# A change to a kernel

A Trainium2 kernel in Tile for eight cores. Each change is traced through the code before it is run; then its result is given, and at the end why.

## The inputs

From the reference program:

~~~python
kernel_name = 'mk_adaln_ffn_d1_seqx_r2_4e4282'
~~~

The reference program's inputs, by name, type and shape, before any split over the cores:

~~~text
x: bfloat16 [8, 512, 512]
cond_256: bfloat16 [8, 128]
L0_cond_q_right: bfloat16 [4, 128]
L0_cond_spectral_gate: bfloat16 [1, 1, 1, 128]
L0_ffn_gate_w: bfloat16 [8, 512]
L0_ffn_w1: bfloat16 [8, 512, 512]
L0_ffn_w2: bfloat16 [8, 512, 512]
~~~

## The kernel

This version passes the check below.

~~~python
import numpy as np
import ml_dtypes
from concourse import mybir, bass
import concourse.tile as tile
from concourse.libnrt import PhysicalAddress, logical_to_physical_core_id, get_dma_mask_from_physical
AF = mybir.ActivationFunctionType
ALU = mybir.AluOpType
AX = mybir.AxisListType
BF = mybir.dt.bfloat16
F32 = mybir.dt.float32
def input_shard_spec():
    ax = ("core_a", "core_b", "hbm")
    return {"x": (ax, None, None), "L0_ffn_w1": (ax, None, None), "L0_ffn_w2": (ax, None, None)}
def _consts():
    p = np.arange(128)
    perm = np.zeros((128, 45), np.float32)
    Lt = [[(0, 1), (1, -1), (2, -1), (3, -1)], [(1, 1), (0, 1), (3, -1), (2, 1)],
          [(2, 1), (3, 1), (0, 1), (1, -1)], [(3, 1), (2, -1), (1, 1), (0, 1)]]
    Rt = [[(0, 1), (1, 1), (2, 1), (3, 1)], [(1, -1), (0, 1), (3, -1), (2, 1)],
          [(2, -1), (3, 1), (0, 1), (1, -1)], [(3, -1), (2, -1), (1, 1), (0, 1)]]
    for i in range(4):
        for k in range(4):
            q, s = Lt[i][k]
            perm[q, i * 4 + k] = s
    for k in range(4):
        for j in range(4):
            q, s = Rt[k][j]
            perm[8 + q, 16 + j * 4 + k] = s
    perm[12, 32] = 1
    for r in range(8):
        perm[r, 33 + r] = 1
    for r in range(4):
        perm[8 + r, 41 + r] = 1
    ident = np.eye(128)
    U = (p[:, None] < p[None, :]).astype(np.float32)
    ones = np.ones((128, 128))
    iota = np.broadcast_to((np.arange(64) - 128.0).reshape(1, 4, 1, 16), (128, 4, 8, 16)).reshape(128, 512)
    gmask = (p[:, None] // 16 == np.arange(8)[None, :]).astype(np.float32)
    e8 = np.arange(8)
    th = np.where(e8[None, :] < e8[:, None], 0.0, np.where(e8[None, :] > e8[:, None], 1.2e-38, 3e38))
    th = np.broadcast_to(th.astype(np.float32).reshape(1, 64), (128, 64))
    ca = np.concatenate([ident, perm], 1).astype(ml_dtypes.bfloat16)
    cb = np.concatenate([U, ones, U - 1, iota, gmask], 1).astype(ml_dtypes.bfloat16)
    sel = (p[:, None] % 16 == p[None, :] % 16).astype(np.float32)
    o = np.arange(2)
    kk = (p[:, None] // 16) * 2 + o[None, :] + 1
    steps = np.concatenate([kk * (16.0 ** -i) for i in range(1, 7)], 1)
    rk8 = np.broadcast_to(-(np.arange(8) + 1.0).reshape(1, 8), (128, 8))
    iqf = -128.0 + 16 * np.arange(4)[None, :] + p[:, None] % 16
    cf = np.concatenate([th, sel, gmask, steps, rk8, iqf, -193 - iqf], 1).astype(np.float32)
    return ca, cb, cf
def kernel(tc, ins, outs):
    nc = tc.nc
    out = outs[0]
    can, cbn, cfn = _consts()
    cad = nc.inline_tensor(np.ascontiguousarray(can), name="cad")
    cbd = nc.inline_tensor(np.ascontiguousarray(cbn), name="cbd")
    cfd = nc.inline_tensor(np.ascontiguousarray(cfn), name="cfd")
    x, w1, w2 = ins["x"], ins["L0_ffn_w1"], ins["L0_ffn_w2"]
    V, A, P, T = nc.vector, nc.scalar, nc.gpsimd, nc.tensor
    with tc.sbuf_pool(name="sb", bufs=1) as sb, tc.sbuf_pool(name="rot", bufs=2) as rot2, \
            tc.psum_pool(name="tp", bufs=2) as ptp, tc.psum_pool(name="mm", bufs=4) as pmm, \
            tc.psum_pool(name="sm", bufs=2) as psm:
        xs = sb.tile([128, 4, 512], BF, name="xs")
        w1s = sb.tile([128, 4, 512], BF, name="w1s")
        w2s = sb.tile([128, 4, 512], BF, name="w2s")
        S = sb.tile([13, 128], BF, name="S")
        gw = sb.tile([8, 512], BF, name="gw")
        ca = sb.tile(list(can.shape), BF, name="ca")
        cb = sb.tile(list(cbn.shape), BF, name="cb")
        cf = sb.tile(list(cfn.shape), F32, name="cf")
        eps = sb.tile([128, 1], F32, name="eps")
        mhalf = sb.tile([128, 2], F32, name="mhalf")
        P.memset(mhalf[:], -0.5)
        dum = sb.tile([128, 1], F32, name="dum")
        V.memset(eps[:], 1e-8)
        xv = x[0].rearrange("(t p) d -> p t d", p=128)
        A.dma_start(out=ca[:], in_=cad[:, :])
        A.dma_start(out=S[12:13, :], in_=ins["L0_cond_spectral_gate"][0, 0, :, :])
        A.activation(dum[:], eps[:], AF.Exp)
        P.dma_start(out=gw[:], in_=ins["L0_ffn_gate_w"][:, :])
        nc.sync.dma_start(out=xs[:, 0:2, :], in_=xv[:, 0:2, :])
        nc.sync.dma_start(out=S[0:8, :], in_=ins["cond_256"][:, :])
        nc.sync.dma_start(out=S[8:12, :], in_=ins["L0_cond_q_right"][:, :])
        nc.sync.dma_start(out=xs[:, 2:4, :], in_=xv[:, 2:4, :])
        nc.sync.dma_start(out=w1s[:], in_=w1[0].rearrange("(t p) d -> p t d", p=128))
        nc.sync.dma_start(out=cf[:], in_=cfd[:, :])
        nc.sync.dma_start(out=cb[:], in_=cbd[:, :])
        nc.sync.dma_start(out=w2s[:], in_=w2[0].rearrange("(t p) d -> p t d", p=128))
        ident, perm = ca[:, 0:128], ca[:, 128:173]
        U, ones, Um1 = (cb[:, k * 128:(k + 1) * 128] for k in range(3))
        iota, gmask = cb[:, 384:896], cb[:, 896:904]
        th, sel, gmf, steps, rk8 = cf[:, 0:64], cf[:, 64:192], cf[:, 192:200], cf[:, 200:212], cf[:, 212:220]
        iq = [cf[:, 220:224], cf[:, 224:228]]
        wu = sb.tile([128, 512], BF, name="wu")
        V.memset(wu[:], 0.0)
        wT1 = sb.tile([128, 4, 512], BF, name="wT1")
        wT2 = sb.tile([128, 4, 512], BF, name="wT2")
        w1r = sb.tile([128, 4, 512], BF, name="w1r")
        D = sb.tile([128, 4, 4, 128], BF, name="D")
        NG = (4, 3)
        iotar = sb.tile([128, 512], BF, name="iotar")
        xga = [sb.tile([128, 8, 4, NG[k], 16], BF, name=f"xga{k}") for k in range(2)]
        xgr = [sb.tile([128, 8, 4, NG[k], 16], BF, name=f"xgr{k}") for k in range(2)]
        Ra = sb.tile([128, 8, 4], F32, name="Ra")
        kpm = sb.tile([128, 8, 4], BF, name="kpm")
        Ka = sb.tile([128, 8, 4], BF, name="Ka")
        Yb = [sb.tile([128, NG[q // 2], 256], BF, name=f"Yb{q}") for q in range(4)]
        rec = [sb.tile([128, 8, 256], BF, name=f"rec{k}") for k in range(8)]
        ob = [sb.tile([128, 256], BF, name=f"ob{k}") for k in range(8)]
        def warm(n):
            w_ = pmm.tile([128, 512], F32, name="wps", tag="mm")
            for _ in range(n):
                T.matmul(w_[:], lhsT=wu[:, 0:128], rhs=wu[:], start=True, stop=True)
        def wtrans(src, dst, m, eng):
            ps = ptp.tile([128, 4, 2, 128], BF, name="ps", tag="tp")
            for u in range(2):
                for j in range(4):
                    T.transpose(ps[:, j, u, :], src[:, m + u, j * 128:(j + 1) * 128], ident)
            return lambda j2: eng(out=dst[:, j2 * 2:j2 * 2 + 2, m * 128:(m + 2) * 128], in_=ps[:, j2 * 2:j2 * 2 + 2, :, :].rearrange("p j u c -> p j (u c)"))
        ET = mybir.EngineType
        with tc.collective(replica_groups=[list(range(8))], shared_outs=[t[:] for t in xgr + [Ra, Ka] + Yb + rec], sems=16) as cc:
          with tc.manual_schedule(engines={ET.PE, ET.DVE, ET.Activation, ET.Pool}):
            warm(6)
            xT = sb.tile([128, 4, 512], BF, name="xT")
            def xtrans(t):
                ps = ptp.tile([128, 4, 128], BF, name="ps", tag="tp")
                for j in range(4):
                    T.transpose(ps[:, j, :], xs[:, t, j * 128:(j + 1) * 128], ident)
                A.copy(out=xT[:, :, t * 128:(t + 1) * 128], in_=ps[:])
            xtrans(0)
            pp = psm.tile([128, 45], F32, name="pp", tag="sm")
            T.matmul(pp[:], lhsT=S[:], rhs=perm[0:13, :], start=True, stop=True)
            gp = psm.tile([128, 4, 8], BF, name="gp", tag="sm")
            for i in range(4):
                T.transpose(gp[:, i, :], gw[:, i * 128:(i + 1) * 128], ident[0:8, 0:8])
            xtrans(1)
            xtrans(2)
            xtrans(3)
            warm(1)
            pr = sb.tile([128, 45], F32, name="pr")
            V.tensor_copy(out=pr[:], in_=pp[:])
            sq = sb.tile([128, 12], F32, name="sq")
            nn = sb.tile([128, 2], F32, name="nn")
            V.scalar_tensor_tensor(sq[:, 0:8], pr[:, 33:41], 1.0, pr[:, 33:41], op0=ALU.mult, op1=ALU.mult, accum_out=nn[:, 0:1])
            V.scalar_tensor_tensor(sq[:, 8:12], pr[:, 41:45], 1.0, pr[:, 41:45], op0=ALU.mult, op1=ALU.mult, accum_out=nn[:, 1:2])
            mp = sb.tile([128, 4, 4, 4], F32, name="mp")
            V.tensor_tensor(mp[:], pr[:, 0:16].rearrange("p (i k) -> p i k", i=4).unsqueeze(2).to_broadcast([128, 4, 4, 4]),
                            pr[:, 16:32].rearrange("p (j k) -> p j k", j=4).unsqueeze(1).to_broadcast([128, 4, 4, 4]), op=ALU.mult)
            gt = sb.tile([128, 4, 8], F32, name="gt")
            V.tensor_copy(out=gt[:], in_=gp[:])
            sn = sb.tile([128, 2], F32, name="sn")
            P.tensor_scalar(sn[:], nn[:], 1e-8, None, op0=ALU.add)
            rn = sb.tile([128, 2], F32, name="rn")
            P.tensor_tensor(rn[:], sn[:], mhalf[:], op=ALU.pow)
            M = sb.tile([128, 4, 4], F32, name="M")
            V.tensor_reduce(out=M[:], in_=mp[:], axis=AX.X, op=ALU.add)
            G = sb.tile([128, 4, 8], F32, name="G")
            gm = sb.tile([128, 4, 8, 4], F32, name="gm")
            V.tensor_tensor(gm[:], M[:].rearrange("p i j -> p j i").unsqueeze(2).to_broadcast([128, 4, 8, 4]),
                            gt[:].rearrange("p i e -> p e i").unsqueeze(1).to_broadcast([128, 4, 8, 4]), op=ALU.mult)
            V.tensor_reduce(out=G[:], in_=gm[:], axis=AX.X, op=ALU.add)
            sc = sb.tile([128, 1], F32, name="sc")
            V.scalar_tensor_tensor(sc[:], rn[:, 0:1], rn[:, 1:2], pr[:, 32:33], op0=ALU.mult, op1=ALU.mult)
            G3 = sb.tile([128, 4, 3, 8], BF, name="G3")
            V.tensor_scalar(G3[:, :, 0, :], G[:], sc[:], None, op0=ALU.mult)
            Ms = sb.tile([128, 4, 4], F32, name="Ms")
            V.tensor_scalar(Ms[:], M[:], sc[:], None, op0=ALU.mult)
            G1 = sb.tile([128, 4, 8], F32, name="G1")
            V.scalar_tensor_tensor(G1[:], G[:], sc[:], G3[:, :, 0, :], op0=ALU.mult, op1=ALU.subtract)
            V.tensor_copy(out=G3[:, :, 1, :], in_=G1[:])
            V.tensor_tensor(G3[:, :, 2, :], G1[:], G3[:, :, 1, :], op=ALU.subtract)
            for i in range(4):
                V.tensor_scalar(D[:, 0, i, :], ident, Ms[:, i, 0:1], None, op0=ALU.mult)
            for j in range(1, 4):
                P.tensor_tensor(D[:, j, :, :], ident.unsqueeze(1).to_broadcast([128, 4, 128]), Ms[:, :, j].unsqueeze(2).to_broadcast([128, 4, 128]), op=ALU.mult)
            P.tensor_scalar(iotar[:], iota, -1.0, -193.0, op0=ALU.mult, op1=ALU.add)
            w1a_ev = wtrans(w1s, wT1, 0, A.copy)
            w1a_ev(0)
            w1a_ev(1)
            lph = []
            for h in range(2):
                lp = psm.tile([128, 2, 24], F32, name="lp", tag="sm")
                lph.append(lp)
                for u in range(2):
                    for j in range(4):
                        T.matmul(lp[:, u, :], lhsT=xT[:, j, (2 * h + u) * 128:(2 * h + u + 1) * 128], rhs=G3[:, j, :, :].rearrange("p a e -> p (a e)"), start=(j == 0), stop=(j == 3))
            B2, E8 = [128, 2, 8], [128, 2, 8, 8]
            hv = range(2)
            def tl(nm, shape, dt=F32):
                return [sb.tile(shape, dt, name=f"{nm}{h}") for h in hv]
            lg, mx, dl, d2, bf, cx, cs, s9 = (tl(n, sh) for n, sh in (
                ("lg", B2), ("mx", [128, 2]), ("dl", B2), ("d2", E8), ("bf", E8), ("cx", E8), ("cs", B2), ("s9", [128, 2])))
            F4 = [128, 4, 8]
            ex, rk, pb, Q, am, asg = (sb.tile(F4, F32 if n != "asg" else BF, name=n) for n in ("ex", "rk", "pb", "Q", "am", "asg"))
            ri = sb.tile([128, 4], F32, name="ri")
            sm = sb.tile([128, 4], F32, name="smx")
            Rm = sb.tile([128, 8, 4], F32, name="Rm")
            O = sb.tile([128, 4, 4, 8, 16], BF, name="O")
            thv = th.rearrange("p (a b) -> p a b", a=8).unsqueeze(1).to_broadcast(E8)
            po, pmx = [None] * 2, tl("pmx", [128, 2, 8, 16], BF)
            def hs(h):
                return slice(2 * h, 2 * h + 2)
            def f_lg(h):
                V.tensor_reduce(out=lg[h][:], in_=lph[h][:].rearrange("p t (a e) -> p t e a", a=3), axis=AX.X, op=ALU.add)
            def f_mx(h):
                V.tensor_reduce(out=mx[h][:], in_=lg[h][:], axis=AX.X, op=ALU.max)
            def f_dl(h):
                V.tensor_tensor(dl[h][:], lg[h][:], mx[h][:].unsqueeze(2).to_broadcast(B2), op=ALU.subtract)
                A.activation(ex[:, hs(h), :], dl[h][:], AF.Exp)
            def f_d2(h):
                V.tensor_tensor(d2[h][:], lg[h][:].unsqueeze(2).to_broadcast(E8), lg[h][:].unsqueeze(3).to_broadcast(E8), op=ALU.subtract)
            def f_bf(h):
                V.tensor_tensor(bf[h][:], d2[h][:], thv, op=ALU.is_ge)
            def f_sm(h):
                V.tensor_reduce(out=sm[:, hs(h)], in_=ex[:, hs(h), :], axis=AX.X, op=ALU.add)
            def f_s9(h):
                V.tensor_scalar(s9[h][:], sm[:, hs(h)], 0.9, None, op0=ALU.mult)
            def f_cx(h):
                V.tensor_tensor(cx[h][:], bf[h][:], ex[:, hs(h), :].unsqueeze(2).to_broadcast(E8), op=ALU.mult)
            def f_cs(h):
                V.tensor_reduce(out=cs[h][:], in_=cx[h][:], axis=AX.X, op=ALU.add)
            def f_asg(h):
                V.tensor_tensor(asg[:, hs(h), :], cs[h][:], s9[h][:].unsqueeze(2).to_broadcast(B2), op=ALU.is_lt)
            def f_po(h):
                p_ = psm.tile([128, 2, 8], F32, name="po", tag="sm")
                po[h] = p_
                T.matmul(p_[:, 0, :], lhsT=U, rhs=asg[:, 2 * h, :], start=True, stop=True)
                T.matmul(p_[:, 1, :], lhsT=U, rhs=asg[:, 2 * h + 1, :], start=True, stop=False)
                T.matmul(p_[:, 1, :], lhsT=ones, rhs=asg[:, 2 * h, :], start=False, stop=True)
            def f_rk(h):
                V.tensor_reduce(out=rk[:, hs(h), :], in_=bf[h][:], axis=AX.X, op=ALU.add)
            def f_pmx(h):
                V.scalar_tensor_tensor(pmx[h][:].rearrange("p t e q -> p (t e) q"), asg[:, hs(h), :].rearrange("p t e -> p (t e)").unsqueeze(2).to_broadcast([128, 16, 16]), -128.0,
                                       po[h][:].rearrange("p t e -> p (t e)").unsqueeze(2).to_broadcast([128, 16, 16]), op0=ALU.mult, op1=ALU.add)
            def f_O(t, a, b):
                tab = (iotar[:] if t > 1 else iota).rearrange("p (g f) -> p g f", g=4)
                V.tensor_tensor(O[:, t, a:b, :, :].rearrange("p g e q -> p g (e q)"), tab[:, a:b, :],
                                pmx[t // 2][:, t % 2, :, :].rearrange("p e q -> p (e q)").unsqueeze(1).to_broadcast([128, b - a, 128]), op=ALU.is_equal)
            w1b_ev = wtrans(w1s, wT1, 2, A.copy)
            w1b_ev(0)
            for f, h in ((f_lg, 0), (f_lg, 1), (f_mx, 0), (f_d2, 0), (f_dl, 0), (f_mx, 1), (f_bf, 0), (f_dl, 1), (f_d2, 1), (f_cx, 0), (f_sm, 0)):
                f(h)
            w1b_ev(1)
            clock = [0]
            def run(*gens, events=()):
                events = events if isinstance(events, list) else list(events)
                for g_ in gens:
                    for dur, fn in g_:
                        while events and events[0][0] <= clock[0]:
                            events.pop(0)[1]()
                        fn()
                        clock[0] += dur
            psr = {}
            def rot_half(j, f):
                if j not in psr:
                    pr_ = pmm.tile([128, 512], F32, name="mmr", tag="mm")
                    psr[j] = pr_
                def mmf(i):
                    T.matmul(psr[j][:, f * 256:(f + 1) * 256], lhsT=D[:, j, i, :], rhs=wT1[:, i, f * 256:(f + 1) * 256], start=(i == 0), stop=(i == 3))
                for i in range(4):
                    yield 131, lambda i=i: mmf(i)
                if f == 1:
                    A.copy(out=w1r[:, j, :], in_=psr[j][:])
            def ev_po0():
                for f, h in ((f_bf, 1), (f_cs, 0), (f_s9, 0), (f_cx, 1), (f_asg, 0), (f_sm, 1), (f_cs, 1), (f_s9, 1)):
                    f(h)
                f_po(0)
            def ev_po1():
                f_rk(0)
                f_asg(1)
                V.reciprocal(ri[:], sm[:])
                f_rk(1)
                f_po(1)
                P.tensor_tensor(pb[:], ex[:], ri[:].unsqueeze(2).to_broadcast(F4), op=ALU.mult)
                P.tensor_scalar(am[:], asg[:], 1e9, -1e9, op0=ALU.mult, op1=ALU.add)
                f_pmx(0)
                V.scalar_tensor_tensor(Q[:], rk[:], 1.0, pb[:], op0=ALU.add, op1=ALU.subtract)
                V.tensor_tensor(Rm[:].rearrange("p e t -> p t e"), am[:], Q[:], op=ALU.subtract)
                cc.remote_dma_broadcast_einops(Ra[:], Rm[:], remote_sem=cc.sems[2], rearrange="R p S t -> S p R t")
                cc.wait_inc(cc.sems[2], 16, acquire=[Ra[:]])
                f_O(1, 0, 4)
                f_O(0, 0, 3)
                f_pmx(1)
                f_O(3, 0, 1)
            events = [(9500, ev_po0), (10400, ev_po1)]
            clock[0] = 7800
            run(*(rot_half(j, f) for j, f in ((0, 0), (1, 0), (2, 0), (0, 1), (1, 1), (3, 0), (2, 1), (3, 1))), events=events)
            def gmm(ps, lo, hi, t, a, b, j, first, last):
                T.matmul(ps[:, lo:hi, :, :], lhsT=xs[:, t, j * 128:(j + 1) * 128], rhs=O[:, t, a:b, :, :], start=first, stop=last)
            gps = {}
            def gather0a():
                for j in range(4):
                    gps[j] = pmm.tile([128, 4, 8, 16], F32, name="mmg", tag="mm")
                    yield 250, lambda j=j: gmm(gps[j], 0, 4, 1, 0, 4, j, True, False)
                    yield 190, lambda j=j: gmm(gps[j], 0, 3, 0, 0, 3, j, False, False)
            def gather0b(engs):
                for j in range(4):
                    yield 70, lambda j=j: gmm(gps[j], 3, 4, 3, 0, 1, j, False, True)
                    engs[j](out=xga[0][:, :, j, :, :].rearrange("c e g q -> c g e q"), in_=gps[j][:])
            def gather1(engs):
                for j in range(4):
                    ps = pmm.tile([128, 3, 8, 16], F32, name="mmg", tag="mm")
                    yield 190, lambda: gmm(ps, 0, 3, 2, 1, 4, j, True, False)
                    yield 190, lambda: gmm(ps, 0, 3, 3, 1, 4, j, False, True)
                    engs[j](out=xga[1][:, :, j, :, :].rearrange("c e g q -> c g e q"), in_=ps[:])
                gsend(1)
            def gsend(k):
                cc.remote_dma_broadcast_einops(xgr[k][:].rearrange("c s j g q -> c s (j g q)"), xga[k][:].rearrange("c s j g q -> c s (j g q)"), remote_sem=cc.sems[k], rearrange="R p S f -> S p R f")
                cc.wait_inc(cc.sems[k], 16, acquire=[xgr[k][:]])
            def w2t(m):
                def go():
                    ev = wtrans(w2s, wT2, m, A.copy)
                    ev(0)
                    ev(1)
                yield 500, go
            hT = [sb.tile([128, 4, NG[k], 8, 16], BF, name=f"hT{k}") for k in range(2)]
            def w1_half(k):
                for m in range(4):
                    ph = pmm.tile([128, 8, NG[k], 16], F32, name="mmh", tag="mm")
                    def mmf(j):
                        T.matmul(ph[:], lhsT=w1r[:, j, m * 128:(m + 1) * 128], rhs=xgr[k][:, :, j, :, :].rearrange("c s g q -> c s (g q)"), start=(j == 0), stop=(j == 3))
                    for j in range(4):
                        yield 66 * NG[k], lambda j=j: mmf(j)
                    A.activation(hT[k][:, m, :, :, :].rearrange("f g s q -> f s g q"), ph[:], AF.Gelu)
            def w2_piece(k, dq, engs):
                q = 2 * k + dq
                Ys = rot2.tile([128, NG[k], 256], BF, name=f"Ys{k}")
                for g2 in range(2):
                    ng_ = min(2, NG[k] - 2 * g2)
                    py = pmm.tile([128, 2, 256], F32, name="mmy", tag="mm")
                    def mmf(g1, f):
                        T.matmul(py[:, g1, :], lhsT=hT[k][:, f, g2 * 2 + g1, :, :].rearrange("f s q -> f (s q)"), rhs=wT2[:, f, dq * 256:(dq + 1) * 256], start=(f == 0), stop=(f == 3))
                    for g1 in range(ng_):
                        for f in range(4):
                            yield 131, lambda g1=g1, f=f: mmf(g1, f)
                    engs[g2](out=Ys[:, g2 * 2:g2 * 2 + ng_, :], in_=py[:, 0:ng_, :])
                cc.remote_dma_broadcast_einops(Yb[q][:], Ys[:], remote_sem=cc.sems[4 + q], rearrange="R (S p) g f -> S (R p) g f")
                cc.wait_inc(cc.sems[4 + q], 16, acquire=[Yb[q][:]])
            PT = sb.tile([128, 4, 4, 128], BF, name="PT")
            posS = sb.tile([128, 4, 128], BF, name="posS")
            srep = sb.tile([128, 4, 128], BF, name="srep")
            scr = sb.tile([128, 4, 8, 16], BF, name="scr")
            GR = ((0, 3), (0, 4), (1, 4), (0, 4))
            def posrep():
                ps = ptp.tile([128, 4, 128], BF, name="pst", tag="tp")
                def mmf():
                    for t in range(4):
                        T.transpose(ps[:, t, :], pmx[t // 2][:, t % 2, :, :].rearrange("p e q -> p (e q)"), ident)
                yield 300, mmf
                A.copy(out=posS[:], in_=ps[:])
            def f_pt0(h, g):
                t0 = 2 * h
                if (h, g) in ((0, 3), (1, 0)):
                    t0 += 1
                V.tensor_scalar(PT[:, t0:2 * h + 2, g, :], posS[:, t0:2 * h + 2, :], iq[h][:, g:g + 1], None, op0=ALU.is_equal)
            fills = [(h, g) for h in range(2) for g in range(4)]
            def sreps(h):
                hs_ = slice(2 * h, 2 * h + 2)
                V.tensor_tensor(scr[:, hs_, :, :], pb[:, hs_, :].unsqueeze(3).to_broadcast([128, 2, 8, 16]),
                                Ka[:].rearrange("p e t -> p t e")[:, hs_, :].unsqueeze(3).to_broadcast([128, 2, 8, 16]), op=ALU.mult)
                ps = ptp.tile([128, 2, 128], BF, name="psr", tag="tp")
                def mmf():
                    for u in range(2):
                        T.transpose(ps[:, u, :], scr[:, 2 * h + u, :, :].rearrange("p e q -> p (e q)"), ident)
                yield 140, mmf
                A.copy(out=srep[:, 2 * h:2 * h + 2, :], in_=ps[:])
                for t in (2 * h, 2 * h + 1):
                    a, b = GR[t]
                    V.tensor_tensor(PT[:, t, a:b, :], PT[:, t, a:b, :], srep[:, t, :].unsqueeze(1).to_broadcast([128, b - a, 128]), op=ALU.mult)
            def scatter(k, dq, u):
                q = 2 * k + dq
                t = 2 * k + u
                po2 = pmm.tile([128, 256], F32, name="mmo", tag="mm")
                if k == 0:
                    L = [(g, Yb[dq][:, g, :]) for g in range(3 + u)]
                else:
                    L = [(0, Yb[dq][:, 3, :])] * u + [(g, Yb[q][:, g - 1, :]) for g in range(1, 4)]
                def mmf():
                    for i, (g, yv) in enumerate(L):
                        T.matmul(po2[:], lhsT=PT[:, t, g, :], rhs=yv, start=(i == 0), stop=(i == len(L) - 1))
                yield 131 * len(L), mmf
                V.tensor_tensor(ob[2 * q + u][:], po2[:], xs[:, t, dq * 256:(dq + 1) * 256], op=ALU.add)
            def p2p(ks):
                for arm in tc.SwitchCoreId([mybir.EngineType.Pool], n=128):
                    me = arm.logical
                    r = me % 8
                    sphys = int(arm) % 128
                    dphys = logical_to_physical_core_id(me - r, arm.node_id_4) % 128
                    pa = PhysicalAddress.from_phys(dphys, node_id=arm.node_id_4)
                    if r != 0:
                        mask = get_dma_mask_from_physical(sphys, dphys)
                        for k in ks:
                            cc.remote_dma(rec[k][:, r, :], ob[k][:], remote_sem=cc.sems[8 + k], pid=pa.pnc, routing_id=pa.rid, dma_engine_mask=mask)
                    else:
                        n = sum(bin(get_dma_mask_from_physical(logical_to_physical_core_id(me + q, arm.node_id_4) % 128, sphys)).count('1') for q in range(1, 8))
                        for k in ks:
                            cc.wait_inc(cc.sems[8 + k], n, acquire=[rec[k][:]])
            sst = {}
            def ev_a0():
                Rf = Ra[:].rearrange("p s t -> p (s t)")
                gA = sb.tile([128, 8, 32], BF, name="gA")
                V.tensor_tensor(gA[:], Rf.unsqueeze(1).to_broadcast([128, 8, 32]), rk8.unsqueeze(2).to_broadcast([128, 8, 32]), op=ALU.is_ge)
                cA = sb.tile([128, 8], BF, name="cA")
                with nc.allow_low_precision(reason='integers up to 32'):
                    V.tensor_reduce(out=cA[:], in_=gA[:], axis=AX.X, op=ALU.add)
                sst["cA"] = cA
            def ev_a():
                Rf = Ra[:].rearrange("p s t -> p (s t)")
                tA = psm.tile([128, 8], F32, name="tA", tag="sm")
                T.matmul(tA[:], lhsT=ones, rhs=sst["cA"][:], start=True, stop=True)
                nA = sb.tile([128, 1], F32, name="nA")
                jA = sb.tile([128, 8], F32, name="jA")
                V.tensor_scalar(jA[:], tA[:], 511.5, 0.0, op0=ALU.is_lt, op1=ALU.add, accum_out=nA[:])
                rA = sb.tile([128, 1], F32, name="rA")
                V.tensor_scalar(rA[:], nA[:], 1.0, None, op0=ALU.add)
                Rk = sb.tile([128, 8, 32], F32, name="Rk")
                V.scalar_tensor_tensor(Rk[:], Rf.unsqueeze(1).to_broadcast([128, 8, 32]), rA[:], gmf.unsqueeze(2).to_broadcast([128, 8, 32]), op0=ALU.add, op1=ALU.mult)
                Ru = sb.tile([128, 32], F32, name="Ru")
                V.tensor_scalar(Ru[:], Rf, rA[:], None, op0=ALU.add)
                sst.update(Rk=Rk, Ru=Ru)
                sst["rp"] = ptp.tile([128, 256], F32, name="rp", tag="tp")
            def ev_rp():
                rp = sst["rp"]
                T.matmul(rp[:], lhsT=sel, rhs=sst["Rk"][:].rearrange("p a s -> p (a s)"), start=True, stop=True)
                base = sb.tile([128, 7], F32, name="base")
                V.memset(base[:, 0:1], 0.0)
                sst.update(Rr=rp, base=base, thr=steps[:, 0:2])
                counts(0)
            def counts(it):
                cnt = rot2.tile([128, 2], BF, name="cnt")
                junk = rot2.tile([128, 2, 256], BF, name="junk")
                for o in range(2):
                    V.tensor_scalar(junk[:, o, :], sst["Rr"][:], sst["thr"][:, o:o + 1], 0.0, op0=ALU.is_ge, op1=ALU.add, accum_out=cnt[:, o:o + 1])
                sst["cnt"] = cnt
                if it < 5:
                    pre = steps[:, 2:4]
                    if it:
                        pre = rot2.tile([128, 2], F32, name="pre")[:]
                        V.tensor_scalar(pre, steps[:, 2 * it + 2:2 * it + 4], sst["base"][:, it:it + 1], None, op0=ALU.add)
                    sst["pre"] = pre
                for _ in range(2):
                    if fills and it:
                        f_pt0(*fills.pop(0))
            def ev_level(it):
                base = sst["base"]
                tot = psm.tile([128, 2, 8], F32, name="tot", tag="sm")
                for o in range(2):
                    T.matmul(tot[:, o, :], lhsT=sst["cnt"][:, o:o + 1].to_broadcast([128, 128]), rhs=gmask, start=True, stop=True)
                nk = rot2.tile([128, 1], F32, name="nk")
                jk = rot2.tile([128, 16], F32, name="jk")
                V.tensor_scalar(jk[:], tot[:].rearrange("p o g -> p (o g)"), 511.5, 0.0, op0=ALU.is_ge, op1=ALU.add, accum_out=nk[:])
                if it < 5:
                    thr = rot2.tile([128, 2], F32, name="thr")
                    V.scalar_tensor_tensor(thr[:], nk[:].to_broadcast([128, 2]), 16.0 ** -(it + 1), sst["pre"], op0=ALU.mult, op1=ALU.add)
                    sst["thr"] = thr
                V.scalar_tensor_tensor(base[:, it + 1:it + 2], nk[:], 16.0 ** -(it + 1), base[:, it:it + 1], op0=ALU.mult, op1=ALU.add)
                if it < 5:
                    counts(it + 1)
                    return
                v = base[:, 6:7]
                gtk = sb.tile([128, 32], BF, name="gtk")
                ng = sb.tile([128, 1], BF, name="ng")
                V.tensor_scalar(gtk[:], sst["Ru"][:], v, 0.0, op0=ALU.is_gt, op1=ALU.add, accum_out=ng[:])
                eq = sb.tile([128, 32], BF, name="eq")
                V.tensor_scalar(eq[:], sst["Ru"][:], v, None, op0=ALU.is_equal)
                eqc = sb.tile([128, 32], BF, name="eqc")
                V.tensor_tensor_scan(eqc[:], ones[:, 0:32], eq[:], 0.0, op0=ALU.mult, op1=ALU.add)
                sst.update(gtk=gtk, ng=ng, eq=eq, eqc=eqc)
            def ev_keep():
                kp = psm.tile([128, 32], F32, name="kp", tag="sm")
                T.matmul(kp[:], lhsT=ones, rhs=sst["ng"][:].to_broadcast([128, 32]), start=True, stop=False)
                T.matmul(kp[:], lhsT=Um1, rhs=sst["eq"][:], start=False, stop=False)
                T.matmul(kp[:], lhsT=ones, rhs=sst["eqc"][:], start=False, stop=True)
                ek = sb.tile([128, 32], BF, name="ek")
                V.scalar_tensor_tensor(ek[:], kp[:], 511.5, sst["eq"][:], op0=ALU.is_lt, op1=ALU.mult)
                V.tensor_tensor(kpm[:].rearrange("p s t -> p (s t)"), sst["gtk"][:], ek[:], op=ALU.add)
                cc.remote_dma_broadcast_einops(Ka[:], kpm[:], remote_sem=cc.sems[3], rearrange="R p S t -> S p R t")
                cc.wait_inc(cc.sems[3], 16, acquire=[Ka[:]])
            def ev_run(*gens):
                run(*gens)
            T0 = 14100
            events = [(T0, ev_a), (T0 + 1300, ev_rp)]
            T1 = T0 + 2300
            events += [(T1 + 1560 * it, lambda it=it: ev_level(it)) for it in range(6)]
            T2 = T1 + 1560 * 5 + 1250
            events += [(T2, ev_keep)]
            clock[0] = 12200
            ev_a0()
            run(gather0a())
            f_O(2, 1, 4)
            run(gather0b((V.tensor_copy, A.copy, V.tensor_copy, A.copy)))
            gsend(0)
            f_O(3, 1, 4)
            run(w2t(0), gather1((A.copy,) * 4), posrep(), events=events)
            A.activation(dum[:], xga[1][:, 0, 3, 0, 0:1], AF.Gelu)
            run(w2t(2), w1_half(0), w2_piece(0, 0, (A.copy, A.copy)), w2_piece(0, 1, (A.copy, A.copy)), events=events)
            T3 = T2 + 2400
            events += [(T3, lambda: ev_run(sreps(0)))]
            run(w1_half(1), events=events)
            while events:
                events.pop(0)[1]()
            run(scatter(0, 0, 0), scatter(0, 0, 1))
            p2p((0, 1))
            run(scatter(0, 1, 0), scatter(0, 1, 1))
            p2p((2, 3))
            run(w2_piece(1, 0, (A.copy, V.tensor_copy)), sreps(1), w2_piece(1, 1, (A.copy, V.tensor_copy)))
            run(scatter(1, 0, 0), scatter(1, 0, 1))
            p2p((4, 5))
            run(scatter(1, 1, 0), scatter(1, 1, 1))
            p2p((6, 7))
        for arm in tc.SwitchCoreId([mybir.EngineType.SP], n=128):
            if arm.logical % 8 == 0:
                for k in range(8):
                    t, dq = 2 * (k // 4) + k % 2, (k // 2) % 2
                    nc.sync.dma_start(out=out[0, t * 128:(t + 1) * 128, dq * 256:(dq + 1) * 256], in_=ob[k][:])
                    nc.sync.dma_start(out=out[1:8, t * 128:(t + 1) * 128, dq * 256:(dq + 1) * 256].rearrange("r p d -> p r d"), in_=rec[k][:, 1:8, :])
~~~

## The check

Each version is built for the chip and then run in the instruction-level simulator with its race detector on. The run must end, and the outputs must be finite and agree with the reference within bounds. A version can fail by a data race, a semaphore race, a deadlock, NaN or inf, wrong values, a read of memory that it has not written, or a refusal by the build. The simulator fills memory that was never written with NaN and refuses most reads of bytes that still belong to an earlier tile. Tile gives a tile its slot at its first write; tiles of one tag take their slots in the order in which the code first writes them, while other ready work may be reordered; a deadlock over slots is found when the kernel is built.

## Change 1, to the kernel above

~~~diff
--- before.py
+++ after.py
@@ -289,25 +289,23 @@
             def gmm(ps, lo, hi, t, a, b, j, first, last):
                 T.matmul(ps[:, lo:hi, :, :], lhsT=xs[:, t, j * 128:(j + 1) * 128], rhs=O[:, t, a:b, :, :], start=first, stop=last)
             gps = {}
-            def gather0a():
+            def gsend(k, a):
+                cc.remote_dma_broadcast_einops(xgr[k][:, :, a:a + 2, :, :].rearrange("c s j g q -> c s (j g q)"), xga[k][:, :, a:a + 2, :, :].rearrange("c s j g q -> c s (j g q)"), remote_sem=cc.sems[k], rearrange="R p S f -> S p R f")
+                if a:
+                    cc.wait_inc(cc.sems[k], 32, acquire=[xgr[k][:]])
+            def gather(k, engs):
                 for j in range(4):
-                    gps[j] = pmm.tile([128, 4, 8, 16], F32, name="mmg", tag="mm")
-                    yield 250, lambda j=j: gmm(gps[j], 0, 4, 1, 0, 4, j, True, False)
-                    yield 190, lambda j=j: gmm(gps[j], 0, 3, 0, 0, 3, j, False, False)
-            def gather0b(engs):
-                for j in range(4):
-                    yield 70, lambda j=j: gmm(gps[j], 3, 4, 3, 0, 1, j, False, True)
-                    engs[j](out=xga[0][:, :, j, :, :].rearrange("c e g q -> c g e q"), in_=gps[j][:])
-            def gather1(engs):
-                for j in range(4):
-                    ps = pmm.tile([128, 3, 8, 16], F32, name="mmg", tag="mm")
-                    yield 190, lambda: gmm(ps, 0, 3, 2, 1, 4, j, True, False)
-                    yield 190, lambda: gmm(ps, 0, 3, 3, 1, 4, j, False, True)
-                    engs[j](out=xga[1][:, :, j, :, :].rearrange("c e g q -> c g e q"), in_=ps[:])
-                gsend(1)
-            def gsend(k):
-                cc.remote_dma_broadcast_einops(xgr[k][:].rearrange("c s j g q -> c s (j g q)"), xga[k][:].rearrange("c s j g q -> c s (j g q)"), remote_sem=cc.sems[k], rearrange="R p S f -> S p R f")
-                cc.wait_inc(cc.sems[k], 16, acquire=[xgr[k][:]])
+                    ps = pmm.tile([128, NG[k], 8, 16], F32, name="mmg", tag="mm")
+                    if k == 0:
+                        yield 250, lambda: gmm(ps, 0, 4, 1, 0, 4, j, True, False)
+                        yield 190, lambda: gmm(ps, 0, 3, 0, 0, 3, j, False, False)
+                        yield 70, lambda: gmm(ps, 3, 4, 3, 0, 1, j, False, True)
+                    else:
+                        yield 190, lambda: gmm(ps, 0, 3, 2, 1, 4, j, True, False)
+                        yield 190, lambda: gmm(ps, 0, 3, 3, 1, 4, j, False, True)
+                    engs[j](out=xga[k][:, :, j, :, :].rearrange("c e g q -> c g e q"), in_=ps[:])
+                    if j % 2:
+                        gsend(k, j - 1)
             def w2t(m):
                 def go():
                     ev = wtrans(w2s, wT2, m, A.copy)
@@ -405,6 +403,8 @@
                 with nc.allow_low_precision(reason='integers up to 32'):
                     V.tensor_reduce(out=cA[:], in_=gA[:], axis=AX.X, op=ALU.add)
                 sst["cA"] = cA
+                f_O(2, 1, 4)
+                f_O(3, 1, 4)
             def ev_a():
                 Rf = Ra[:].rearrange("p s t -> p (s t)")
                 tA = psm.tile([128, 8], F32, name="tA", tag="sm")
@@ -440,7 +440,7 @@
                         V.tensor_scalar(pre, steps[:, 2 * it + 2:2 * it + 4], sst["base"][:, it:it + 1], None, op0=ALU.add)
                     sst["pre"] = pre
                 for _ in range(2):
-                    if fills and it:
+                    if fills and it > 1:
                         f_pt0(*fills.pop(0))
             def ev_level(it):
                 base = sst["base"]
@@ -479,22 +479,17 @@
                 cc.wait_inc(cc.sems[3], 16, acquire=[Ka[:]])
             def ev_run(*gens):
                 run(*gens)
-            T0 = 14100
-            events = [(T0, ev_a), (T0 + 1300, ev_rp)]
-            T1 = T0 + 2300
-            events += [(T1 + 1560 * it, lambda it=it: ev_level(it)) for it in range(6)]
-            T2 = T1 + 1560 * 5 + 1250
+            T0 = 13300
+            events = [(T0, ev_a), (T0 + 1150, ev_rp)]
+            T1 = T0 + 2150
+            events += [(T1 + 1600 * it, lambda it=it: ev_level(it)) for it in range(6)]
+            T2 = T1 + 1600 * 5 + 1250
             events += [(T2, ev_keep)]
             clock[0] = 12200
             ev_a0()
-            run(gather0a())
-            f_O(2, 1, 4)
-            run(gather0b((V.tensor_copy, A.copy, V.tensor_copy, A.copy)))
-            gsend(0)
-            f_O(3, 1, 4)
-            run(w2t(0), gather1((A.copy,) * 4), posrep(), events=events)
+            run(gather(0, (A.copy,) * 4), gather(1, (A.copy,) * 4), posrep(), events=events)
             A.activation(dum[:], xga[1][:, 0, 3, 0, 0:1], AF.Gelu)
-            run(w2t(2), w1_half(0), w2_piece(0, 0, (A.copy, A.copy)), w2_piece(0, 1, (A.copy, A.copy)), events=events)
+            run(w2t(0), w2t(2), w1_half(0), w2_piece(0, 0, (A.copy, A.copy)), w2_piece(0, 1, (A.copy, A.copy)), events=events)
             T3 = T2 + 2400
             events += [(T3, lambda: ev_run(sreps(0)))]
             run(w1_half(1), events=events)
~~~

### Trace

1. Hunks in diff order.
 - a) `gather0a`, `gather0b`, `gather1` and the old `gsend(k)` go. `gather(k, engs)` uses one `[128, NG[k], 8, 16]` fp32 tile of tag "mm" per j. `gsend(k, a)` sends half of the j axis, waiting for 32 on `cc.sems[k]` after the second half.
 - b) `ev_a0` gains `f_O(2, 1, 4)` and `f_O(3, 1, 4)` (writes of O).
 - c) `counts` pops fills only for `it > 1` (PT, posS).
 - d) T0, T1 and T2 change, the level pitch becomes 1600, and the separate gather runs become one. All xga evacuations go to ScalarE, and `w2t(0)` moves to just before `w2t(2)` (tag "tp").

2. Late-bound names in `gather`. Do `lambda: gmm(ps, ..., j, ...)` see a later j or ps? `run` calls `fn()` before asking the generator for its next item, and an event popped before `fn()` does not advance that generator. At every j the lambda therefore sees its own tile. Closed by `for dur, fn in g_: ... fn()`.

3. PSUM accumulation for k=0. `gmm(ps, 0, 4, 1, 0, 4, j, True, False)` writes all 512 columns with start. Then groups 0..2 add t=0, and group 3 adds t=3 with `stop=True`. The Trainium skill's PSUM page says a first_mm clears the bits of the whole bank and quadrants. Here one start opens the bank, nothing else starts in it, and the later matmuls find set bits and add. For k=1 the tile is 3*8*16*4 = 1536 bytes; the start covers groups 1..3 of t=2 and t=3 adds. These are the old sums.

4. Who writes O before these reads? O[:,1,0:4], O[:,0,0:3] and O[:,3,0:1] come from `ev_po1`. O[:,2,1:4] and O[:,3,1:4] now come from `ev_a0`, called before the run. They need pmx[1], written by `f_pmx(1)` in `ev_po1`, and iotar, written by Pool earlier. All are written first.

5. Send halves. With a=0, `gsend(0, 0)` follows the copies of j=0 and j=1 and reads j 0:2; `gsend(0, 2)` follows j=3 and reads j 2:4. The slice keeps (j g q) mergeable: j steps NG*16 elements, so a run is 2*4*16*2 = 256 bytes for k=0 and 192 for k=1. The s step remains 512 or 384 bytes. Source and destination have equal shapes and `R p S f -> S p R f` is unchanged. Does the second half overlap the first? For k=0, in each 512-byte s block, bytes 0..255 and 256..511: disjoint, both in xga and in xgr. ScalarE's write of j=2 while the first half is read touches other bytes.

6. Semaphore count. The old code waited for 16 for one broadcast from each of eight cores, so a sender contributes 2 to a receiver per broadcast. Two broadcasts give 2*2*8 = 32. Can 32 be met with one transfer missing? The Trainium skill's DMA page warns that two DMAs in flight sharing a semaphore can satisfy an intermediate count early. Here there is no intermediate wait: `if a:` places the only wait at the full total, which needs every increment. The semaphores are per k, so sems[0] and sems[1] do not mix. The acquire covers the whole `xgr[k][:]`, and the first reader, `w1_half(k)`, comes after it. Closed by `cc.wait_inc(cc.sems[k], 32, acquire=[xgr[k][:]])`.

7. Clock by hand. Start 12200. gather(0) has 4*510 = 2040, ending 14240; gather(1) has 4*380, ending 15760; posrep ends 16060. `ev_a` (13300) pops at 13470, in j=2 of gather(0). `ev_rp` (14450) pops at 14620. `ev_level(0)` (15450) pops at 15570, before posrep. Then w2t(0) and w2t(2) end at 17060, and `ev_level(1)` (17050) pops there. Levels 2 to 4 are at 18650, 20250 and 21850, level 5 at 23450 and keep at 24700. w1_half(0) ends at 21284 and the two w2 pieces end at 25476, so keep pops inside the second piece. T3 is 27100, inside w1_half(1), which runs 25476 to 28784.

8. Does a fill read posS before posrep? `ev_level(0)` calls `counts(1)` ahead of posrep, and under the old condition it would pop a fill reading unwritten posS. `if fills and it > 1` prevents that. The first fill is in `counts(2)`, from `ev_level(1)`, after posrep. Are all eight popped? it = 2, 3, 4, 5 gives two each, 8 of 8: (0,0) to (1,3). Every PT block that `sreps` and `scatter` read is filled before `sreps(0)` at T3.

9. Slots of tag "tp", bufs=2. `rp` is first written in `ev_rp` and lives until `counts(5)` in `ev_level(4)`. After it come pst, the w2t(0) tile and the w2t(2) tile, where formerly pst and w2t(2) followed. Could a later tile need rp's slot while PE must pass it to reach `ev_level`? The slots come from a free pool: pst is released by the `A.copy` into posS, the w2t(0) tile by its two copies, then w2t(2). Each release precedes the next tile's first write in program order and, once `counts(0)` has run, needs nothing more from rp's consumers. Strict alternation would have locked the old order too: rp, pst, w2t(2) there came ahead of `ev_level(4)`. That version passes, so the one remaining slot suffices, also for one more tile in sequence.

10. Tag "mm", bufs=4. gather(0) takes the four slots that the psr tiles release by the w1r copies. gather(1) j=0 waits for ScalarE's copy of gather(0) j=0, which needs only earlier matmuls. w1_half follows likewise. Tag "sm": tA, tot and kp keep their order, each read by VectorE before two later ones are written.

11. Cross-engine cycle? PE now meets the tA matmul in the middle of gather(0). It waits for cA, which waits for Ra; Rm was sent by all cores in `ev_po1`, before any of this. VectorE does gA, cA, then the two `f_O` calls, then jA after tA. ScalarE's copies wait only for earlier matmuls. The new order has only backward dependencies.

12. Communication order across cores. Each core issues the xgr[0] halves, then the xgr[1] halves, then Yb[0], Ka, Yb[1]. Formerly Ka followed Yb[1]; now keep pops inside the second w2 piece, ahead of that send. The order is the same on all eight cores, and Ka needs only kpm, so even a blocking wait for it is met. `T2` and `T3` still have kpm and Ka ahead of `sreps(0)`.

13. w2t(0) now writes wT2 rows 0..1 after the gathers; its first reader is `w2_piece(0, 0)`, after both w2t calls. `A.activation(dum...)` reads xga[1] j=3 after its copy. `gps` is left empty and unread.

14. Weighing. The riskiest access is the remote write of the first xgr half, which carries no wait of its own; it closes by the 32 in step 6. The fills close exactly at eight. What stays uncertain is only how the builder treats two broadcasts on one semaphore, with no printed line against it. The forecast is a pass.

Verdict before the run: it passes the check (chance of passing: 86 in 100).

### Result

The version passed the check.

## Why change 1 passed

A near version read memory that it had not written, or went out of bounds:

~~~text
concourse.bass_interp.WorkerFailure: Worker process crashed during simulation: 1 (exit code 1), 2 (exit code 1), 3 (exit code 1), 4 (exit code 1), 5 (exit code 1), 6 (exit code 1), 7 (exit code 1), 8 (exit code 1)
Worker 1 raised RuntimeError: Attempt to read data for sbuf tensor posS_407 (id: 96) accessed memory that's uninitialized
(The other workers' errors are in this exception's `raised`, and on stderr.)
~~~

From that version to this one:

~~~diff
--- before.py
+++ after.py
@@ -441,5 +441,5 @@
                     sst["pre"] = pre
                 for _ in range(2):
-                    if fills and it:
+                    if fills and it > 1:
                         f_pt0(*fills.pop(0))
             def ev_level(it):
~~~

The most delicate point is the first read of `posS`. `posrep` writes it with `A.copy(out=posS[:], in_=ps[:])`; `f_pt0` reads it whenever `counts` pops a fill.

The new `T0 = 13300` puts `T1` at 15450. `ev_level(0)` is therefore called at clock 15570, during the last j of `gather(1, ...)`, while `posrep` starts only at 15760. `ev_level(0)` calls `counts(1)`. In the near version the condition was `if fills and it:`, which is true for it = 1, so the code emitted reads of `posS` ahead of its only write. The message names exactly that tensor: "sbuf tensor posS_407 ... uninitialized".

`if fills and it > 1:` moves the first pop to `counts(2)`, called from `ev_level(1)` at 17060, after `posrep`. Calls 2 to 5 now pop two each, so all eight fills are emitted before `sreps(0)`, whose event time is 27100. The old schedule needed no such guard: `T1` was 16400 and `posrep` started at 16260, so `ev_level(0)` came after it.

The rule, from the check and the message, is that a VectorE read of an SBUF tile, like that of `posS` here, must have a write of the same tile before it. The split send closes separately: each broadcast, sent by all eight cores, adds 16, and the single wait asks for 32.

On a chip. No chip run of this version is shown, and a pass in the simulator leaves that open.

The trace in hindsight. The forecast was right. Step 8 decided it: it asked whether a fill reads `posS` before `posrep`, and closed that with `if fills and it > 1`; step 7 supplied the clock (15570 against 15760), which recounts correctly. One detail is false, without effect on the verdict: step 13 says that `w2t(0)` writes "wT2 rows 0..1", but `dst[:, j2 * 2:j2 * 2 + 2, m * 128:(m + 2) * 128]` with m = 0 writes columns 0 to 255 of all four blocks of `wT2`; its conclusion holds, because `w2_piece(0, 0)`, the first reader, still comes after both `w2t` calls. The pass settles, for the simulator, the doubt left in step 14 about two broadcasts on one semaphore. Step 9 rested partly on the old order of the "tp" tiles having passed; the build found no slot deadlock in the new order.

To carry over. When event times in a hand-written schedule move earlier, recompute where each event is called, and check that every buffer its callbacks read has already been written in the order the code emits.
